# A change to a kernel

A Trainium2 kernel in raw Bass. Each change is traced through the code before it is run; then its result is given, and at the end why.

## The inputs

The reference program's inputs, by name, type and shape:

~~~text
x: float32 [6250, 128]
src: int32 [206250]
dst: int32 [206250]
edge_type_9: int32 [206250]
L0_gnn_W_msg: float32 [128, 128]
L0_gnn_b_msg: float32 [128]
L0_gnn_edge_embed: float32 [9, 128]
L0_gnn_W_ih: float32 [384, 128]
L0_gnn_W_hh: float32 [384, 128]
L0_gnn_b_ih: float32 [384]
L0_gnn_b_hh: float32 [384]
L1_gnn_fc_weight: float32 [128, 128]
L1_gnn_attn: float32 [1, 1, 128]
L1_gnn_eps: float32 [1]
~~~

## The kernel

This version passes the check below. Parts that the changes do not touch are left out, as marked.

~~~python
from contextlib import ExitStack, contextmanager
import concourse.bass as bass
from concourse import mybir
F32 = mybir.dt.float32
F16 = mybir.dt.float16
BF16 = mybir.dt.bfloat16
I32 = mybir.dt.int32
ALU = mybir.AluOpType
ACT = mybir.ActivationFunctionType
AX = mybir.AxisListType
RMAX = bass.bass_isa.ReduceOp.max
P = 128
CHUNK = 7
NC = 4
GROUP = CHUNK * NC
STEP = 4
# ... lines 17 to 22 stand in the diff
W = 6
CG = P // W
ROWS = CG * W
GB = ROWS // CG
BATCH = 7
RING = 2 * BATCH
CB = 3
LN_EPS = 1e-5
LEAK = 0.2
FAR = 1.0e6
def graph_layers(nc, x, src, dst, edge_type, W_msg, b_msg, edge_embed, W_ih, W_hh, b_ih, b_hh,
                 fc_weight, attn, eps, out):
    N, D = x.shape
    E = src.shape[0]
    NT = edge_embed.shape[0]
    assert D == P and W_ih.shape == (3 * D, D)
    NG = -(-E // (P * GROUP))
    TILES = NG * GROUP
    QN = QUAD * NODES
    NQ = -(-N // QN)
    NTL = NQ * QUAD
    SPANS = -(-N // P)
    NPAD = NTL * NODES
    MAXB = NG * SPANS
    KW = -(-(MAXB + 1) // P)
    GC = NG - 1
    CT = GC * GROUP
    CGN = CT // CG
    NBK = -(-CT // ROWS)
    CTX = NBK * P
    LO = P - NT
    HI = -(-N // LO)
    HW = HI * W
    PW = 3 * D + NT
    XROW = PW + 1
    WIDE = max(NPAD, NTL * D, HI * ROWS, 4 * CTX)
    assert CT == CGN * CG and CGN % 2 == 0 and (2 * CG) % RING == 0 and (2 * CG) % CB == 0
    assert N + P <= NPAD + 1 and HW <= 512 and PW <= 512 and NBK <= 16 and 3 * CTX <= NTL * D
    assert N * 2203 < 2 ** 24 and all(n * 2203 >> 18 == n // LO for n in range(N))
    rows = nc.dram_tensor("rows", [NPAD, 2 * D], F32).ap()
    parts = nc.dram_tensor("parts", [NPAD, 3 * D], BF16).ap()
    first_of = nc.dram_tensor("first_of", [1, P * KW], I32).ap()
    column_of = nc.dram_tensor("column_of", [1, P * KW], I32).ap()
    first_row = nc.dram_tensor("first_row", [1, P * KW], F32).ap()
    dst_rows = nc.dram_tensor("dst_rows", [P, TILES], F32).ap()
    NBT = -(-TILES // P)
    dst_row = nc.dram_tensor("dst_row", [1, NBT * P * P], F32).ap()
    dst_left = nc.dram_tensor("dst_left", [TILES, P], F32).ap()
    with ExitStack() as whole:
        def sb(name, shape, dt, ctx=whole):
            return ctx.enter_context(nc.sbuf_tensor(name, shape, dt))
        def psum(name, shape, dt, ctx):
            return ctx.enter_context(nc.psum_tensor(name, shape, dt))
        def sem(name):
            return whole.enter_context(nc.semaphore(name))
        nodes = sb("nodes", [NODES, NTL, D], F32)
        work = sb("work", [P, WIDE], F32)
        sums = sb("sums", [P, max(NPAD, 4 * CTX)], F32)
        small_rows = sb("small_rows", [P, max(NPAD, HI * D)], F32)
        counts = small_rows[0:NT, :]
        src_tab = sb("src_tab", [P, TILES], I32)
        bodies_i = sb("bodies_i", [P, 1], I32)
        trips_i = sb("trips_i", [P, 1], I32)
        skip_i = sb("skip_i", [P, 1], I32)
        iota_f = sb("iota_f", [P, P], F32)
        ident = sb("ident", [P, P], F32)
        ident_b = sb("ident_b", [P, P], BF16)
        wT = sb("wT", [P, 8, D], F32)
        table = sb("table", [NT, D], F32)
        bih = sb("bih", [P, 3], F32)
        bhh = sb("bhh", [P, 3], F32)
        brz = sb("brz", [P, 2], F32)
        a_all = sb("a_all", [P, D], F32)
        c_x = sb("c_x", [NODES, 1], F32)
        ones = sb("ones", [P, 1], F32)
        rdeg = sb("rdeg", [NODES, NTL], F32)
        stats = sb("stats", [NODES, QUAD, 6], F32)
        moments = sb("moments", [NODES, NTL, 2], F32)
        rstd = sb("rstd", [NODES, NTL], F32)
        dl = sb("dl", [P, GROUP], F32)
        idx = sb("idx", [P, NC, CHUNK], I32)
        chunk_begun = sem("chunk_begun")
        @contextmanager
        def every_body(eng):
            bodies = eng.value_load(bodies_i[0:1, 0:1], min_val=1, max_val=MAXB)
            with eng.Fori(0, bodies) as k:
                yield k
        def node_of(eng, k):
            return eng.value_load(first_of[:, bass.ds(k, 1)], min_val=0, max_val=N - 1)
        def column(eng, k):
            return eng.value_load(column_of[:, bass.ds(k, 1)], min_val=0, max_val=TILES - GROUP)
# ... lines 114 to 121 left out
        with ExitStack() as ph:
# ... lines 123 to 216 left out
            with nc.Block() as block:
# ... lines 218 to 294 left out
                def _(act):
# ... lines 296 to 305 left out
                    act.dma_start(a_all[:], attn.rearrange("a b f -> (a b) f").to_broadcast([P, D])
# ... lines 307 to 337 left out
                def _(pe):
# ... lines 339 to 356 left out
                    for g in range(GB):
                        mm = pe.matmul(small_ps[0:ROWS, 256 + g * NBK:256 + (g + 1) * NBK],
                                       spread_of[0:ROWS, g, :, :].rearrange("p t d -> p (t d)"),
                                       from_head[0:ROWS, :], start=True, stop=True)
                    mm.then_inc(head_summed, 1)
# ... lines 362 to 368 left out
                def _(dve):
                    last = slice(full * GROUP, TILES)
                    dve.memset(tiles_i[:, :, NBK - 1, :], 0).then_inc(tiles_set, 1)
                    dve.memset(src_tab[:, last], 0).then_inc(pads_done, 1)
                    dve.memset(dst_i[:, last], -1).then_inc(pads_done, 1)
                    dve.memset(type_i[:, last], 0).then_inc(pads_done, 1)
# ... lines 375 to 384 left out
                    dve.tensor_scalar(row_i[:, 1:2], row_i[:, 0:1], 43.0, None, ALU.mult).then_inc(coding, 1)
# ... lines 386 to 389 left out
                    dve.scalar_tensor_tensor(out=row_f[:, 1:2], in0=row_i[:, 1:2], scalar=-float(W),
                                             in1=row_f[:, 0:1], op0=ALU.mult, op1=ALU.add).then_inc(coding, 1)
# ... lines 392 to 403 left out
                    dve.tensor_tensor(heads[0:ROWS, :, :],
                                      base_f[0:ROWS, :].unsqueeze(2).to_broadcast([ROWS, NBK, GB]),
                                      head_of[0:ROWS, :, 0].unsqueeze(1).to_broadcast([ROWS, NBK, GB]), ALU.mult
                                      ).then_inc(base_done, 1)
                    dve.tensor_scalar(scaled_i, src_w, 2203.0, None, ALU.mult).then_inc(coding, 1)
# ... lines 409 to 411 left out
                    dve.scalar_tensor_tensor(out=low_f, in0=high_i, scalar=-float(LO), in1=src_w,
                                             op0=ALU.mult, op1=ALU.add).then_inc(low_done, 1)
# ... lines 414 to 423 left out
                    dve.scalar_tensor_tensor(out=code_0, in0=high_i, scalar=float(W), in1=near,
                                             op0=ALU.mult, op1=ALU.add).then_inc(coding, 1)
                    dve.wait_ge(base_done, 3)
                    dve.tensor_tensor(away, near, from_head[0:ROWS, :].unsqueeze(2).to_broadcast(shape), ALU.add
# ... lines 428 to 430 left out
                    dve.scalar_tensor_tensor(out=good, in0=near, scalar=0.0, in1=good, op0=ALU.is_ge, op1=ALU.mult
                                             ).then_inc(coding, 1)
                    dve.wait_ge(coding, 10)
                    dve.scalar_tensor_tensor(out=good, in0=away, scalar=float(P), in1=good, op0=ALU.is_lt,
                                             op1=ALU.mult).then_inc(coding, 1)
                    dve.wait_ge(coding, 11)
                    dve.scalar_tensor_tensor(out=good, in0=away, scalar=0.0, in1=good, op0=ALU.is_ge, op1=ALU.mult
                                             ).then_inc(coding, 1)
                    dve.wait_ge(coding, 12)
                    dve.scalar_tensor_tensor(out=code, in0=code_0, scalar=1.0, in1=good, op0=ALU.add, op1=ALU.mult
# ... lines 441 to 443 left out
                    dve.scalar_tensor_tensor(out=left_f, in0=good, scalar=FAR, in1=dst_w, op0=ALU.mult, op1=ALU.add
                                             ).then_inc(left_done, 1)
                    dve.wait_ge(head_summed, 3)
                    dve.tensor_scalar(column_no[0:ROWS, :, :],
                                      small_ps[0:ROWS, 256:256 + GB * NBK].rearrange("p (g b) -> p b g", b=NBK),
                                      row_f[0:ROWS, 1:2], None, ALU.add)
# ... lines 450 to 457 left out
                    dve.tensor_scalar(far[:], dst_t[:, last], 0.0, FAR, ALU.is_lt, ALU.mult).then_inc(prep, 1)
# ... lines 459 to 464 left out
                    dve.tensor_scalar(ext[0:ROWS, 2 * NG:2 * NG + 1], least[0:ROWS, :], -1.0, 1.0,
                                      ALU.mult, ALU.add)
                    dve.wait_ge(prep, 1)
                    dve.tensor_tensor(far[:], far[:], dst_t[:, last], ALU.add).then_inc(prep, 1)
# ... lines 469 to 472 left out
                    dve.tensor_scalar(ext[:, 0:NG], ext[:, 0:NG], -1.0, None, ALU.mult).then_inc(ext_done, 1)
# ... lines 474 to 478 left out
                    dve.tensor_tensor(table[:], table[:], bmsg[:], ALU.add)
                    dve.tensor_tensor(brz[:], bih[:, 0:2], bhh[:, 0:2], ALU.add)
                    dve.tensor_scalar(c_x[:], c_x[:], 2.0, None, ALU.add)
                    dve.wait_ge(ext_reduced, 1)
                    dve.tensor_scalar(low[:], ext_all[:, 0:NG], -1.0, None, ALU.mult).then_inc(prep, 1)
                    dve.tensor_tensor(span_f[:], ext_all[:, NG:2 * NG], ext_all[:, 0:NG], ALU.add).then_inc(prep, 1)
# ... lines 485 to 489 left out
                    dve.tensor_scalar(nwin[:], win_i[:], 1.0, None, ALU.add).then_inc(prep, 1)
                    dve.wait_ge(prep, 7)
                    dve.tensor_tensor_scan(upto[:], unit[:], nwin[:], 0.0, ALU.mult, ALU.add).then_inc(prep, 1)
# ... lines 493 to 495 left out
                    dve.tensor_copy(bodies_i[:], upto[:, NG - 1:NG])
                    dve.tensor_copy(skip_i[:], upto[:, GC - 1:GC])
                    dve.tensor_tensor(trips_f[:], ext_all[:, 2 * NG:2 * NG + 1], upto[:, GC - 1:GC], ALU.mult
# ... lines 499 to 506 left out
                    dve.tensor_tensor(trips_i[:], trips_f[:], top[:], ALU.add)
                    dve.tensor_copy(last_past[:], past[:, :, NG - 1])
                    dve.tensor_reduce(of_k[:, 0, :], past[:], AX.X, ALU.add).then_inc(prep, 1)
                    dve.tensor_tensor(prod[:], past[:], step[:].unsqueeze(1).to_broadcast(by_body), ALU.mult
                                      ).then_inc(prep, 1)
                    dve.wait_ge(prep, 14)
                    dve.tensor_tensor(past[:], past[:], nwin[:].unsqueeze(1).to_broadcast(by_body), ALU.mult
                                      ).then_inc(prep, 1)
                    dve.tensor_reduce(of_k[:, 1, :], prod[:], AX.X, ALU.add).then_inc(prep, 1)
                    dve.wait_ge(prep, 15)
                    dve.tensor_reduce(of_k[:, 2, :], past[:], AX.X, ALU.add).then_inc(prep, 1)
                    dve.wait_ge(prep, 17)
                    dve.tensor_tensor(of_k[:, 2, :], k_f[:], of_k[:, 2, :], ALU.subtract).then_inc(prep, 1)
                    dve.tensor_scalar(of_k[:, 1, :], of_k[:, 1, :], low[:, 0:1], None, ALU.add).then_inc(prep, 1)
                    dve.wait_ge(prep, 19)
                    dve.scalar_tensor_tensor(out=first_k[:], in0=of_k[:, 2, :], scalar=float(P), in1=of_k[:, 1, :],
                                             op0=ALU.mult, op1=ALU.add).then_inc(prep, 1)
                    dve.tensor_scalar(column_ki[:], of_k[:, 0, :], float(NG - 1), float(GROUP), ALU.min, ALU.mult
# ... lines 525 to 530 left out
                    dve.scalar_tensor_tensor(out=first_k[:], in0=last_past[:], scalar=FAR, in1=first_k[:],
                                             op0=ALU.mult, op1=ALU.add).then_inc(tables_done, 1)
        with layer0 as ph:
# ... lines 534 to 542 left out
            got = sb("got0", [P, NC, CHUNK, D], F32, ph)
# ... lines 544 to 552 left out
            sum_ps = psum("sum_ps", [P, 512], F32, ph)
# ... lines 554 to 565 left out
            added = sem("added0")
# ... lines 567 to 572 left out
            dl_done = sem("dl_done0")
            hot_done = sem("hot_done0")
            hot_cast = sem("hot_cast")
            summed = sem("summed0")
# ... lines 577 to 581 left out
            def every_left(eng):
                trips = eng.value_load(trips_i[0:1, 0:1], min_val=1, max_val=2 * MAXB)
                with eng.Fori(0, trips) as k:
                    yield k
            with nc.Block() as block:
                @block.sync
                def _(sp):
# ... lines 589 to 594 left out
                    body, bodies, tmp = (sp.alloc_register(f"{name}_left") for name in ("body", "bodies", "tmp"))
                    sp.reg_mov(body, sp.value_load(skip_i[0:1, 0:1], min_val=1, max_val=MAXB))
                    sp.reg_mov(bodies, sp.value_load(bodies_i[0:1, 0:1], min_val=1, max_val=MAXB))
                    with every_left(sp) as k:
                        at_body = sp.snap(body, min_val=0, max_val=P * KW - 1)
# ... lines 600 to 608 left out
                        for c in range(NC):
                            sp.wait_ge(summed, NC * k + c + 1)
# ... lines 611 to 613 left out
                        sp.reg_alu(body, body, 1, op=ALU.add)
                        sp.reg_alu(tmp, body, bodies, op=ALU.is_lt)
                        sp.reg_alu(body, body, tmp, op=ALU.mult)
                    sp.wait_ge(nodes_in, 16 * ((ft > 0) + (fr > 0)))
                @block.gpsimd
                def _(pool):
# ... lines 620 to 622 left out
                    with every_left(pool) as k:
                        for c in range(NC):
                            pool.wait_ge(idx_in[c], 16 * k + 16)
                            pool.sem_inc(chunk_begun, 1)
                            for i in range(CHUNK):
                                pool.indirect_dma_start(
                                    got[:, c, i, :], None, x,
# ... lines 630 to 632 left out
                def _(dve):
                    def columns_of(g, h):
                        dve.tensor_copy(now[:, h, :, :], tab[:, :, bass.ds(CG * g, CG)]).then_inc(now_done, 1)
                    def add_group(g, at):
                        dve.wait_ge(posted, g + 3)
                        dve.wait_ge(added, 2 * g + 2)
                        dve.tensor_tensor(sums[:, bass.ds(at, P)], sums[:, bass.ds(at, P)], out_ps[:, 0:P], ALU.add
                                          ).then_inc(added, 1)
                        dve.tensor_tensor(counts[:, bass.ds(at, P)], counts[:, bass.ds(at, P)],
                                          out_ps[0:NT, P:2 * P], ALU.add).then_inc(added, 1)
# ... lines 643 to 646 left out
                    def base_of(g):
                        return dve.value_load(base_i[:].rearrange("o b g -> o (b g)")[:, bass.ds(g, 1)],
                                              min_val=0, max_val=N - 1)
# ... lines 650 to 677 left out
                    dve.sem_inc(added, 2)
# ... lines 679 to 689 left out
                    with every_left(dve) as k:
                        dve.wait_ge(body_in, 64 * k + 64)
                        dve.wait_ge(hot_done, NC * k + 1)
                        dve.tensor_scalar(dl[:], dst_now[:], first_now[:], None, ALU.subtract).then_inc(dl_done, 1)
                        dve.sem_inc(body_begun, 1)
                        at = dve.value_load(at_now[0:1, 0:1], min_val=0, max_val=N - 1)
                        for c in range(NC):
                            n = NC * k + c
                            if c == 0:
                                dve.wait_ge(dl_done, k + 1)
                            dve.wait_ge(summed, n + NC - 1)
# ... lines 701 to 712 left out
                        dve.wait_ge(added, 2 * CGN + 2 * k + 2)
                        dve.tensor_tensor(sums[:, bass.ds(at, P)], sums[:, bass.ds(at, P)], acc_s[:, 0, :], ALU.add
                                          ).then_inc(added, 1)
                        dve.tensor_tensor(counts[:, bass.ds(at, P)], counts[:, bass.ds(at, P)], acc_s[0:NT, 1, :],
                                          ALU.add).then_inc(added, 1)
                @block.scalar
                def _(act):
# ... lines 720 to 744 left out
                    with every_left(act) as k:
# ... lines 746 to 748 left out
                        act.wait_ge(summed, NC * k + NC + NC)
                        act.wait_ge(added, 2 * CGN + 2 * k + 2)
                        act.copy(acc_s[:, 0, :], sum_ps[:, 0:P])
                        act.copy(acc_s[0:NT, 1, :], cnt_ps[0:NT, 0:P]).then_inc(drained, 1)
                @block.tensor
                def _(pe):
                    def apply(g, h, b0, b1):
                        for b in range(b0, b1):
                            mm = pe.matmul(span_ps[0:ROWS, h, 0:PW], cols_sb[:, h, b, :], x_parts[:, b, 0:PW],
                                           start=(b == 0), stop=(b == HI - 1))
                            if b == HI - 1:
                                mm.then_inc(applied, 1)
# ... lines 761 to 763 left out
                    def post(g, h):
                        pe.wait_ge(s_copied, g + 3)
                        pe.wait_ge(place_done, g + 1)
                        pe.wait_ge(added, 2 * g + 2)
# ... lines 768 to 790 left out
                    pe.sem_inc(summed, NC)
# ... lines 792 to 798 left out
                    with every_left(pe) as k:
                        for c in range(NC):
# ... lines 801 to 804 left out
                            for i in range(CHUNK):
# ... lines 806 to 808 left out
                                mm = pe.matmul(sum_ps[:, 0:P], got[:, c, i, :], hot[:, c % 2, i, :],
                                               start=(n == 0), stop=(n == GROUP - 1))
                            mm.then_inc(summed, 1)
        with ExitStack() as ph:
            msg = sb("msg", [P, QN], F32, ph)
            r_s = sb("r_s", [P, QN], F32, ph)
# ... lines 815 to 842 left out
            with nc.Block() as block:
# ... lines 844 to 884 left out
                def _(act):
# ... lines 886 to 896 left out
                    for q in range(NQ):
# ... lines 898 to 901 left out
                        act.activation(r_s[:], r_ps[:, 0:QN], ACT.Sigmoid, bias=brz[:, 0:1]).then_inc(r_done, 1)
                        act.wait_ge(gates, 3 * q + 6)
                        act.wait_ge(y_done, 4 * q + 4)
                        act.activation(z_s[:], z_ps[:, 0:QN], ACT.Sigmoid, bias=brz[:, 1:2]).then_inc(z_done, 1)
# ... lines 906 to 913 left out
                def _(dve):
# ... lines 915 to 925 left out
                    for q in range(NQ):
# ... lines 927 to 929 left out
                        dve.scalar_tensor_tensor(out=t_s[:], in0=h_ps[:, 0:QN], scalar=bhh[:, 2:3], in1=r_s[:],
                                                 op0=ALU.add, op1=ALU.mult).then_inc(pre_done, 1)
                        dve.wait_ge(pre_done, 2 * q + 3)
                        dve.tensor_tensor(t_s[:], t_s[:], i_ps[:, 0:QN], ALU.add).then_inc(pre_done, 1)
# ... lines 934 to 939 left out
                        dve.tensor_tensor(d_s[:], d_s[:], z_s[:], ALU.mult).then_inc(y_done, 1)
                        dve.wait_ge(y_done, 4 * q + 6)
                        dve.tensor_tensor(d_s[:], d_s[:], n_s[:], ALU.add).then_inc(y_done, 1)
                        dve.wait_ge(y_done, 4 * q + 7)
                        dve.tensor_tensor(work[:, cols], work[:, cols], d_s[:], ALU.add).then_inc(y_done, 1)
# ... lines 945 to 947 left out
                    dve.tensor_scalar(rstd[:], moments[:, :, 1], LN_EPS, None, ALU.add).then_inc(spread, 1)
# ... lines 949 to 961 left out
        with ExitStack() as ph:
# ... lines 963 to 986 left out
            with nc.Block() as block:
                @block.vector
                def _(dve):
                    for q in range(NQ + 2):
# ... lines 991 to 996 left out
                        if q < NQ:
                            for t in range(q * QUAD, (q + 1) * QUAD):
                                dve.tensor_scalar(nodes[:, t, :], nodes[:, t, :], moments[:, t, 0:1],
                                                  rstd[:, t:t + 1], ALU.subtract, ALU.mult).then_inc(normed, 1)
# ... lines 1001 to 1012 left out
                def _(pe):
                    pe.sem_inc(p_done, 2)
                    for q in range(NQ):
# ... lines 1016 to 1031 left out
                        for i in range(QUAD):
                            mm = pe.matmul(p_ps[:, b, i, :], f_s[:, b, i * NODES:(i + 1) * NODES], wT[:, 1, :],
                                           start=True, stop=True)
                        mm.then_inc(p_done, 1)
# ... lines 1036 to 1078 left out
        with ExitStack() as ph:
            got = sb("got1", [P, NS, STEP, 2 * D], F32, ph)
            whot = sb("whot", [P, NS, STEP, P], F32, ph)
            hot_t = sb("hot_t", [P, NS, STEP * P], BF16, ph)
            dst_b = work[:, 0:NS * STEP * P].rearrange("p (c e) -> p c e", c=NS)
            apart1 = sb("apart1", [P, STEP * P], BF16, ph)
            idx1 = sb("idx1", [P, NS, STEP], I32, ph)
# ... lines 1086 to 1093 left out
            l_s = sb("l_s", [P, STEP, D], F32, ph)
            r_s = sb("r_s1", [P, STEP, D], F32, ph)
            pr_s = sb("pr_s", [P, STEP, D], F32, ph)
            q_s = sb("q_s", [P, NS, STEP], F32, ph)
            e_s = sb("e_s", [P, NS, STEP], F32, ph)
            gate_s = sb("gate_s", [P, NS, STEP], F32, ph)
            eg_s = sb("eg_s", [P, NS, STEP], F32, ph)
            w_s = sb("w_s", [P, NS, STEP], F32, ph)
            er_ps = psum("er_ps", [P, NS, STEP * D], F32, ph)
            sum_ps = psum("sum_ps1", [P, 512], F32, ph)
# ... lines 1104 to 1112 left out
            er_done = sem("er_done")
            q_done = sem("q_done")
            gate_done = sem("gate_done")
            s_done = sem("s_done")
            leaked = sem("leaked")
            l_done = sem("l_done")
            e_done = sem("e_done")
            eg_done = sem("eg_done")
            w_done = sem("w_done")
            dl_done = sem("dl_done1")
            whot_done = sem("whot_done")
            summed = sem("summed1")
            zeros_set = sem("zeros_set")
            added = sem("added1")
            body_begun = sem("body_begun1")
            LATE = 2
            with nc.Block() as block:
                @block.sync
                def _(sp):
                    def load_first(k):
                        sp.dma_start(first_t[:], first_row[:, bass.ds(k, 1)].to_broadcast([P, 1])).then_inc(first_in, 16)
                    def load_dst(c, col):
                        sp.dma_start(dst_b[:, c, :],
                                     dst_row[:, bass.ds(col * P + c * STEP * P, STEP * P)].to_broadcast([P, STEP * P])
                                     ).then_inc(dst_in[c], 16)
                    def load_idx(c, col):
                        sp.dma_start(idx1[:, c, :], src_tab[:, bass.ds(col + c * STEP, STEP)]).then_inc(idx_in[c], 16)
                    def load_window(h, at):
                        sp.dma_start(win[:, h, :, :].rearrange("p s f -> p (s f)"), parts[bass.ds(at, P), :]
                                     ).then_inc(win_in[h], 16)
                    col = column(sp, 0)
                    load_first(0)
                    for c in range(NS):
                        load_idx(c, col)
                        load_dst(c, col)
                    at_first = node_of(sp, 0)
                    for h in range(2):
                        load_window(h, at_first)
                    with every_body(sp) as k:
                        sp.wait_ge(less_done, k + 1)
                        sp.sem_inc(body_begun, 1)
                        load_first(k + 1)
                        col = column(sp, k)
                        sp.wait_ge(dl_done, k + 1)
                        sp.sem_inc(body_begun, 1)
                        sp.dma_start(dl_in[:], dst_rows[:, bass.ds(col, GROUP)]).then_inc(body_in, 16)
                        sp.dma_start(first_dl[:], first_row[:, bass.ds(k, 1)].to_broadcast([P, 1])).then_inc(body_in, 16)
                        sp.dma_start(at_now[0:1, 0:1], first_of[:, bass.ds(k, 1)]).then_inc(body_in, 16)
                        col_next = column(sp, k + 1)
                        at_next = node_of(sp, k + 1)
                        for c in range(NS):
                            if c in (0, HALF + 1):
                                sp.wait_ge(er_done, NS * k + (HALF if c == 0 else NS) + 1)
                                sp.sem_inc(body_begun, 1)
                                load_window(c > 0, at_next)
                            sp.wait_ge(apart_done, NS * k + c + 1)
                            sp.sem_inc(body_begun, 1)
                            load_dst(c, col_next)
                            sp.wait_ge(gathered[c], 16 * STEP * k + 16 * STEP)
                            sp.sem_inc(body_begun, 1)
                            load_idx(c, col_next)
                        sp.sem_inc(body_begun, 1)
                    bodies = sp.value_load(bodies_i[0:1, 0:1], min_val=1, max_val=MAXB)
                    sp.wait_ge(first_in, bodies * 16 + 16)
                    for h in range(2):
                        sp.wait_ge(win_in[h], bodies * 16 + 16)
                    for c in range(NS):
                        sp.wait_ge(dst_in[c], bodies * 16 + 16)
                        sp.wait_ge(idx_in[c], bodies * 16 + 16)
                    sp.sem_inc(body_begun, 1)
                @block.gpsimd
                def _(pool):
                    with every_body(pool) as k:
                        for c in range(NS):
                            pool.wait_ge(idx_in[c], 16 * k + 16)
                            pool.sem_inc(chunk_begun, 1)
                            pool.wait_ge(summed, NS * k + c + 1)
                            pool.sem_inc(chunk_begun, 1)
                            for i in range(STEP):
                                pool.indirect_dma_start(
# ... lines 1193 to 1211 stand in the diff
                                          sum_ps[:, 0:P], ALU.add).then_inc(added, 1)
# ... lines 1213 to 1269 stand in the diff
                    def match(c, k):
                        m = NS * k + c
                        act.wait_ge(dst_in[c], 16 * k + 16)
                        act.wait_ge(less_done, k + 1)
                        act.wait_ge(hot_done, m + 1)
                        act.activation(apart1[:], dst_b[:, c, :], ACT.Abs, bias=less[:]).then_inc(apart_done, 1)
                        act.wait_ge(apart_done, m + 1)
# ... lines 1277 to 1288 stand in the diff
                        act.wait_ge(dst_in[c], 16)
                        act.wait_ge(less_done, 1)
                        act.wait_ge(hot_done, c + 1)
                        act.activation(apart1[:], dst_b[:, c, :], ACT.Abs, bias=less[:]).then_inc(apart_done, 1)
                        act.wait_ge(apart_done, c + 1)
                        act.activation(hot_t[:, c, :], apart1[:], ACT.Relu, scale=-1.0, bias=one1[:]
                                       ).then_inc(hot_done, 1)
                    with every_body(act) as k:
                        for c in range(NS):
                            n = NS * k + c
                            act.wait_ge(q_done, n + 1)
                            act.activation(gate_s[:, c, :], q_s[:, c, :], ACT.Sigmoid).then_inc(gate_done, 1)
                            act.wait_ge(s_done, n + 1)
                            act.activation(r_s[:], er_ps[:, c, :].rearrange("p (i f) -> p i f", f=D), ACT.Copy,
                                           scale=LEAK).then_inc(leaked, 1)
# ... lines 1304 to 1311 stand in the diff
                        m = NS * k + c
                        if c in (0, HALF):
                            pe.wait_ge(win_in[c > 0], 16 * k + 16)
                        pe.wait_ge(hot_done, m + 2)
                        for i in range(STEP):
                            for part in range(3):
                                mm = pe.matmul(er_ps[:, c, i * D:(i + 1) * D], hot_t[:, c, i * P:(i + 1) * P],
                                               win[:, int(c >= HALF), part, :], start=(part == 0), stop=(part == 2))
                        mm.then_inc(er_done, 1)
                    def sum_rows(c, n):
                        pe.wait_ge(whot_done, n + 3)
                        for i in range(STEP):
                            mm = pe.matmul(sum_ps[:, 0:P], got[:, c, i, D:2 * D], whot[:, c, i, :],
                                           start=(c == 0 and i == 0), stop=(c == NS - 1 and i == STEP - 1))
                        mm.then_inc(summed, 1)
                    pe.sem_inc(er_done, 1)
# ... lines 1328 to 1344 stand in the diff
        with ExitStack() as ph:
            mean_s = sb("mean_s", [NODES, QUAD, D], F32, ph)
            m_ps = psum("m_ps", [NODES, 2, QUAD, D], F32, ph)
            m_turned = sem("m_turned")
            steps = sem("steps")
            spread = sem("spread1")
            finished = sem("finished")
            stored = sem("stored")
            finished_pool = sem("finished_pool")
            S = 2 + 2 * QUAD
            HERE = NTL * 3 // 4 // QUAD * QUAD + QUAD if NQ > 4 else NTL
            def normalise(eng, tiles, done):
                for t in tiles:
                    eng.tensor_scalar(nodes[:, t, :], nodes[:, t, :], moments[:, t, 0:1], rstd[:, t:t + 1],
                                      ALU.subtract, ALU.mult).then_inc(done, 1)
            with nc.Block() as block:
                @block.tensor
                def _(pe):
                    for q in range(NQ):
                        if q >= 2:
                            pe.wait_ge(steps, S * (q - 2) + 2)
                        for i in range(QUAD):
                            tile = q * QUAD + i
                            t = pe.transpose(m_ps[:, q % 2, i, :], sums[:, tile * NODES:(tile + 1) * NODES], ident[:])
                        t.then_inc(m_turned, 1)
                @block.scalar
                def _(act):
                    act.wait_ge(spread, 1)
                    act.activation(rstd[:], rstd[:], ACT.Sqrt).then_inc(spread, 1)
                @block.vector
                def _(dve):
                    dve.sem_inc(steps, 1)
                    for q in range(NQ):
                        t = slice(q * QUAD, (q + 1) * QUAD)
                        dve.wait_ge(m_turned, q + 1)
                        dve.wait_ge(steps, S * q + 1)
                        dve.tensor_tensor(mean_s[:], m_ps[:, q % 2, :, :],
                                          rdeg[:, t].unsqueeze(2).to_broadcast([NODES, QUAD, D]), ALU.mult
                                          ).then_inc(steps, 1)
                        dve.wait_ge(steps, S * q + 2)
                        dve.scalar_tensor_tensor(out=nodes[:, t, :], in0=nodes[:, t, :], scalar=c_x[:],
                                                 in1=mean_s[:], op0=ALU.mult, op1=ALU.add).then_inc(steps, 1)
                        dve.wait_ge(steps, S * q + 3)
                        for i in range(QUAD):
                            dve.bn_stats(stats[:, i, :], nodes[:, q * QUAD + i, :]).then_inc(steps, 1)
                        for i in range(QUAD):
                            dve.wait_ge(steps, S * q + 4 + i)
                            dve.bn_aggr(moments[:, q * QUAD + i, :], stats[:, i, :]).then_inc(steps, 1)
                    dve.wait_ge(steps, S * NQ + 1)
                    dve.tensor_scalar(rstd[:], moments[:, :, 1], LN_EPS, None, ALU.add).then_inc(spread, 1)
                    dve.wait_ge(spread, 2)
                    dve.reciprocal(rstd[:], rstd[:]).then_inc(spread, 1)
                    dve.wait_ge(spread, 3)
                    dve.sem_inc(spread, 1)
                    normalise(dve, range(0, HERE), finished)
                @block.gpsimd
                def _(pool):
                    pool.wait_ge(spread, 4)
                    normalise(pool, range(HERE, NTL), finished_pool)
                @block.sync
                def _(sp):
                    n = 0
                    starts = sorted(range(0, ft, 4), key=lambda t: t - (HERE if t >= HERE else 0))
                    for at in starts:
                        m = min(4, ft - at)
                        if at >= HERE:
                            sp.wait_ge(finished_pool, at - HERE + m)
                        else:
                            sp.wait_ge(finished, at + m)
                        sp.dma_start(out[at * NODES:(at + m) * NODES, :].rearrange("(t p) f -> p t f", p=NODES),
                                     nodes[:, at:at + m, :]).then_inc(stored, 16)
                        n += 1
                    if fr:
                        if ft >= HERE:
                            sp.wait_ge(finished_pool, ft - HERE + 1)
                        else:
                            sp.wait_ge(finished, ft + 1)
                        sp.dma_start(out[ft * NODES:N, :], nodes[0:fr, ft, :]).then_inc(stored, 16)
                        n += 1
                    sp.wait_ge(stored, 16 * n)
# ... lines 1425 to 1441 left out
~~~

## The check

Each version is built for the chip and then run in the instruction-level simulator with its race detector on. The run must end, and the outputs must be finite and agree with the reference within bounds. A version can fail by a data race, a semaphore race, a deadlock, NaN or inf, wrong values, a read of memory that it has not written, or a refusal by the build. The simulator fills memory that was never written with NaN and refuses most reads of bytes that still belong to an earlier tile.

## Change 1, to the kernel above

~~~diff
--- before.py
+++ after.py
@@ -17,6 +17,7 @@
 NS = GROUP // STEP
 EXPAND = 5
 TURN = 6
+FLUSH = 2
 HALF = 3
 NODES = P
 QUAD = 4
@@ -1193,19 +1194,33 @@
                                     got[:, c, i, :], None, rows,
                                     bass.IndirectOffsetOnAxis(ap=idx1[:, c, i:i + 1], axis=0)
                                 ).then_inc(gathered[c], 16)
-                            if c in (HALF - 1, NS - 2):
-                                pool.wait_ge(summed, NS * k + NS + (HALF if c > HALF else 0))
-                                pool.sem_inc(chunk_begun, 1)
+                            pool.wait_ge(er_done, NS * k + c + FLUSH + 2)
+                            pool.sem_inc(chunk_begun, 1)
                 @block.vector
                 def _(dve):
                     def weigh(c, n):
-                        dve.wait_ge(w_done, n + 2)
-                        dve.wait_ge(summed, n + 1)
+                        dve.wait_ge(w_done, n + 3)
                         for i in range(STEP):
                             at = c * STEP + i
                             m = dve.tensor_scalar(whot[:, c, i, :], iota_f[:], dl[:, at:at + 1], w_s[:, c, i:i + 1],
                                                   ALU.is_equal, ALU.mult)
                         m.then_inc(whot_done, 1)
+                    def er_of(c):
+                        return er_ps[:, c, :].rearrange("p (i f) -> p i f", f=D)
+                    def larger(c, n):
+                        dve.wait_ge(leaked, n + 2)
+                        dve.tensor_tensor(l_s[:], r_s[:], er_of(c), ALU.max).then_inc(l_done, 1)
+                    def score(c, n):
+                        dve.wait_ge(l_done, n + 3)
+                        for i in range(STEP):
+                            mm = dve.tensor_tensor_reduce(l_s[:, i, :], l_s[:, i, :], a_all[:], 1.0, 0.0,
+                                                          ALU.mult, ALU.add, e_s[:, c, i:i + 1])
+                        mm.then_inc(e_done, 1)
+                    def gated(c, n):
+                        dve.wait_ge(gate_done, n + 2)
+                        dve.wait_ge(e_done, n + 2)
+                        dve.tensor_tensor(eg_s[:, c, :], e_s[:, c, :], gate_s[:, c, :], ALU.mult
+                                          ).then_inc(eg_done, 1)
                     def add_body(at, k):
                         dve.wait_ge(summed, NS * k + NS)
                         dve.tensor_tensor(sums[:, bass.ds(at, P)], sums[:, bass.ds(at, P)],
@@ -1213,57 +1228,59 @@
                     dve.memset(got[:, NS - LATE:NS, :, D:2 * D], 0.0).then_inc(zeros_set, 1)
                     dve.memset(whot[:, NS - LATE:NS, :, :], 0.0).then_inc(zeros_set, 1)
                     dve.memset(sums[:, 0:NPAD], 0.0).then_inc(zeros_set, 1)
-                    dve.memset(w_s[:, NS - 1, :], 0.0).then_inc(zeros_set, 1)
+                    dve.memset(w_s[:], 0.0).then_inc(zeros_set, 1)
+                    dve.memset(gate_s[:, NS - 1, :], 0.0).then_inc(zeros_set, 1)
+                    dve.memset(r_s[:], 0.0).then_inc(zeros_set, 1)
+                    dve.memset(er_ps[:, NS - 1, :], 0.0).then_inc(zeros_set, 1)
                     dve.memset(one1[:], 1.0).then_inc(zeros_set, 1)
                     dve.tensor_tensor_reduce(pr_s[:, 0, :], ident[:], iota_f[:], -1.0, 0.0,
                                              ALU.mult, ALU.add, pos[:]).then_inc(zeros_set, 1)
                     dve.memset(dl[:], -1.0).then_inc(dl_done, 1)
-                    dve.wait_ge(zeros_set, 6)
+                    dve.wait_ge(zeros_set, 9)
                     dve.wait_ge(dl_done, 1)
                     dve.sem_inc(w_done, 1)
-                    dve.sem_inc(whot_done, 1)
-                    dve.sem_inc(l_done, LATE)
+                    dve.sem_inc(leaked, 1)
+                    dve.sem_inc(gate_done, 1)
+                    dve.sem_inc(l_done, 1)
                     before, now = dve.alloc_register("before"), dve.alloc_register("now")
                     dve.reg_mov(before, 0)
                     dve.reg_mov(now, 0)
                     with every_body(dve) as k:
                         for c in range(NS):
                             n = NS * k + c
-                            el = got[:, c, :, 0:D]
-                            er = er_ps[:, c, :].rearrange("p (i f) -> p i f", f=D)
+                            el, er = got[:, c, :, 0:D], er_of(c)
                             dve.wait_ge(gathered[c], 16 * STEP * k + 16 * STEP)
                             dve.wait_ge(er_done, n + 2)
                             for i in range(STEP):
                                 mm = dve.tensor_tensor_reduce(pr_s[:, i, :], el[:, i, :], er[:, i, :], 1.0, 0.0,
                                                               ALU.mult, ALU.add, q_s[:, c, i:i + 1])
                             mm.then_inc(q_done, 1)
-                            dve.wait_ge(q_done, n + 1)
-                            dve.tensor_tensor(er, el, er, ALU.add).then_inc(s_done, 1)
-                            if c == 1:
+                            larger((c - 1) % NS, n - 1)
+                            if c == LATE:
                                 dve.wait_ge(body_in, 48 * k + 48)
-                                dve.wait_ge(whot_done, n + 1)
+                                dve.wait_ge(whot_done, n)
                                 dve.sem_inc(body_begun, 1)
                                 dve.reg_mov(now, dve.value_load(at_now[0:1, 0:1], min_val=0, max_val=N - 1))
                                 dve.tensor_scalar(dl[:], dl_in[:], first_dl[:], None, ALU.subtract
                                                   ).then_inc(dl_done, 1)
-                                dve.wait_ge(dl_done, k + 2)
-                            weigh((c - 1) % NS, n - 1)
-                            dve.wait_ge(leaked, n + 1)
-                            dve.tensor_tensor(l_s[:], r_s[:], er, ALU.max).then_inc(l_done, 1)
-                            dve.wait_ge(l_done, n + 1 + LATE)
-                            for i in range(STEP):
-                                mm = dve.tensor_tensor_reduce(l_s[:, i, :], l_s[:, i, :], a_all[:], 1.0, 0.0,
-                                                              ALU.mult, ALU.add, e_s[:, c, i:i + 1])
-                            mm.then_inc(e_done, 1)
-                            if c == LATE:
+                            dve.wait_ge(q_done, n + 1)
+                            dve.tensor_tensor(er, el, er, ALU.add).then_inc(s_done, 1)
+                            if c == LATE + 1:
                                 add_body(dve.snap(before, min_val=0, max_val=N - 1), k)
                                 dve.reg_mov(before, now)
-                            dve.wait_ge(gate_done, n + 1)
-                            dve.wait_ge(e_done, n + 1)
-                            dve.tensor_tensor(eg_s[:, c, :], e_s[:, c, :], gate_s[:, c, :], ALU.mult
-                                              ).then_inc(eg_done, 1)
+                            score((c - 1) % NS, n - 1)
+                            if c == LATE:
+                                dve.wait_ge(dl_done, k + 2)
+                            dve.wait_ge(summed, n + 1)
+                            weigh((c - 2) % NS, n - 2)
+                            gated((c - 1) % NS, n - 1)
                     bodies = dve.value_load(bodies_i[0:1, 0:1], min_val=1, max_val=MAXB)
-                    weigh(NS - 1, bodies * NS - 1)
+                    last = bodies * NS - 1
+                    larger(NS - 1, last)
+                    score(NS - 1, last)
+                    weigh(NS - 2, last - 1)
+                    gated(NS - 1, last)
+                    weigh(NS - 1, last)
                     add_body(dve.snap(before, min_val=0, max_val=N - 1), bodies)
                 @block.scalar
                 def _(act):
@@ -1277,12 +1294,15 @@
                         act.wait_ge(er_done, m - TURN + 1)
                         act.activation(hot_t[:, c, :], apart1[:], ACT.Relu, scale=-1.0, bias=one1[:]
                                        ).then_inc(hot_done, 1)
+                    def weight(c, n):
+                        act.wait_ge(eg_done, n + 2)
+                        act.activation(w_s[:, c, :], eg_s[:, c, :], ACT.Sigmoid).then_inc(w_done, 1)
                     def offset(k):
                         act.wait_ge(first_in, 16 * k + 16)
                         act.wait_ge(apart_done, NS * k)
                         act.activation(less[:], first_t[:], ACT.Identity, scale=-1.0, bias=pos[:]).then_inc(less_done, 1)
                     act.sem_inc(hot_done, 1)
-                    act.wait_ge(zeros_set, 6)
+                    act.wait_ge(zeros_set, 9)
                     act.wait_ge(first_in, 16)
                     act.activation(less[:], first_t[:], ACT.Identity, scale=-1.0, bias=pos[:]).then_inc(less_done, 1)
                     for c in range(TURN):
@@ -1304,8 +1324,9 @@
                             if c == 1:
                                 offset(k + 1)
                             match((c + TURN) % NS, k + (c + TURN) // NS)
-                            act.wait_ge(eg_done, n + 1)
-                            act.activation(w_s[:, c, :], eg_s[:, c, :], ACT.Sigmoid).then_inc(w_done, 1)
+                            weight((c - 1) % NS, n - 1)
+                    bodies = act.value_load(bodies_i[0:1, 0:1], min_val=1, max_val=MAXB)
+                    weight(NS - 1, bodies * NS - 1)
                 @block.tensor
                 def _(pe):
                     def expand(c, k):
@@ -1328,17 +1349,19 @@
                     pe.sem_inc(summed, NS - LATE)
                     for c in range(EXPAND):
                         expand(c, 0)
-                    pe.wait_ge(zeros_set, 6)
+                    pe.wait_ge(zeros_set, 9)
                     pe.matmul(sum_ps[:, 0:P], got[:, NS - LATE, 0, D:2 * D], whot[:, NS - LATE, 0, :],
                               start=True, stop=False)
                     with every_body(pe) as k:
                         for c in range(NS):
                             n = NS * k + c
-                            if c == LATE:
-                                pe.wait_ge(added, k + 1)
-                            sum_rows((c - LATE) % NS, n - LATE)
                             pe.wait_ge(l_done, n + 1)
                             expand((c + EXPAND) % NS, k + (c + EXPAND) // NS)
+                            if c == LATE + 1:
+                                pe.wait_ge(added, k + 1)
+                                sum_rows(0, n - LATE - 1)
+                            if c != LATE:
+                                sum_rows((c - LATE) % NS, n - LATE)
                     bodies = pe.value_load(bodies_i[0:1, 0:1], min_val=1, max_val=MAXB)
                     for c in range(NS - LATE, NS):
                         sum_rows(c, bodies * NS - NS + c)
~~~

### Trace

1. Hunks in order.
 - `FLUSH = 2` is a new constant.
 - Pool: two waits on `summed` go. After every chunk's gathers comes `pool.wait_ge(er_done, NS * k + c + FLUSH + 2)`.
 - `weigh`: it waits `w_done` at n + 3 and loses its `summed` wait. `er_of`, `larger`, `score` and `gated` are new helpers over `er_ps`, `r_s`, `l_s`, `e_s`, `gate_s`, `eg_s`.
 - DVE prologue: memsets of all `w_s`, `gate_s[:, 6]`, `r_s` and `er_ps[:, 6]`. The `zeros_set` target is 9. Starting increments are `w_done`, `leaked`, `gate_done` and `l_done` at 1 each, with none for `whot_done`.
 - DVE loop: `larger`, `score` and `gated` run one chunk late, `weigh` two late. `dl` moves to c = 2, `add_body` to c = 3. A drain of five calls follows.
 - ACT: `weight` runs one chunk late, with one call after the loop.
 - PE: `expand` precedes `sum_rows`. `sum_rows(0)` moves from c = 2 to c = 3.

2. Constants: NS = 7, STEP = 4, EXPAND = 5, TURN = 6, HALF = 3, LATE = 2. `zeros_set` increments are got, whot, sums, w_s, gate_s, r_s, er_ps, one1 and pos, which is 9. The waits on DVE, ACT and PE all say 9.

3. Pool pacing. `er_done` starts at 1, so chunk m's expand brings m + 2; the wait n + 4 asks for chunk n + 2. Chunks 0 to 4 are expanded in the PE prologue, chunk 5 at PE n = 0 on `l_done` 1. In a middle trip, chunk n + 2 is expanded at PE n - 3, which needs `larger(n - 5)` and so gather n - 5, already issued. At the last n, PE reaches chunk n + 2 at n - 3, since the loop expands five ahead. Its next-body window, dst and hot inputs are loaded by SP during the current body. No cycle appears here.

4. `l_done` and the er banks. `l_done` is 1 at the start, `larger(-1)` makes 2, and `larger(m)` makes m + 3. PE waits n + 1, hence `larger(n - 2)`, then writes bank (n + 5) % 7 = (n - 2) % 7. That is the bank just freed. Bank 6 is first written at PE n = 1 on `l_done` 2, after the memset and `larger(-1)`. No er bank conflict.

5. Other counts.
 - `leaked(m)` is m + 2 and `larger(n - 1)` waits n + 1.
 - `e_done` after `score(m)` is m + 2 and `gated(n - 1)` waits n + 1.
 - `gate_done(m)` is m + 2.
 - `eg_done` after `gated(m)` is m + 2; `weight(n - 1)` waits n + 1.
 - `w_done` after `weight(m)` is m + 3; `weigh(n - 2)` waits n + 1.
 - `whot_done`: `weigh(-2)` gives 1, `weigh(m)` gives m + 3, as `sum_rows` expects.

 In each mixed-engine semaphore DVE's starting increment precedes ACT's first. ACT's first on `leaked`, `gate_done` and `w_done` follow DVE's `s_done`, `q_done` and `eg_done`, all later in DVE's program. No semaphore race.

6. Is single-buffered `r_s` overwritten early? ACT's copy for n waits `s_done` n + 1, and the add that raises it is issued after `larger(n - 1)`. The Trainium skill describes VectorE as a strict FIFO whose next operation does not start until the pipe empties, with held and unheld exceptions. The printed code itself signals only the last of four DVE writes in `score` and `weigh`. This is weaker than the old explicit `l_done` wait, but the read precedes that add on the same queue. It is kept as a minor doubt.

7. `dl` and registers. At c = 2, `whot_done >= n` means `weigh(n - 3)` = chunk 7k - 1, the last user of the old `dl`. The new `dl` is awaited at k + 2 before `weigh(n - 2)` = chunk 7k. `now` changes at c = 2, `before` is used at c = 3 and then replaced. The addresses stay right.

8. The sum bank. `sum_rows(m)` brings `summed` to m + 8. `add_body(k)` waits 7k + 7, so chunk 7k - 1, summed at PE c = 1. PE skips c = 2. At c = 3 it waits `added` k + 1, then does `sum_rows(0, 7k)` and `sum_rows(1, 7k + 1)`. Order and `start` flags are right. DVE's c = 3 wait needs only PE c = 1, so no deadlock. The PE tail sums chunks 5 and 6.

9. Reuse of `whot`. In the loop, `summed >= n + 1` means chunk n - 7 is done, while `weigh(n - 2)` reuses the slot of chunk n - 9. The drain's `weigh(5, last - 1)` and `weigh(6, last)` reuse slots of last - 8 and last - 7, both covered by the wait at n = last. Steady state and tail hold.

10. The first trip needs its own look, because 5 of `summed` come from `pe.sem_inc(summed, NS - LATE)` and stand for no work. At n = 0 DVE runs `weigh((c - 2) % NS, n - 2)` = `weigh(5, -2)` and writes `whot[:, 5, 0..3, :]`. Who else touches slot 5? `sum_rows(5, -2)` waits `whot_done` 1 and follows that write. The opening matmul is another reader: `pe.matmul(sum_ps[:, 0:P], got[:, NS - LATE, 0, D:2 * D], whot[:, NS - LATE, 0, :], start=True, stop=False)` reads `whot[:, 5, 0, :]`, after waiting only `zeros_set` 9.

11. Does something order that read before the DVE write? DVE's waits up to `weigh(5, -2)` are:
 - `zeros_set` 9 and `dl_done` 1, its own;
 - `gathered[0]` 64, from pool, whose gates are `idx_in[0]` and `summed >= 1`;
 - `er_done` 2, from `expand(0)`, which PE issues before the opening matmul;
 - `leaked` 1, its own;
 - `q_done` 1 and `l_done` 2, its own;
 - `summed >= 1`, met by the increment of 5 made before any expand;
 - `w_done` 1, its own.

 None follows the opening matmul. PE may still be in `expand(1)` to `expand(4)`, which wait on ACT's `match` results and on `win_in[1]`, while DVE proceeds.

12. Was this pair present before? The old trip n = 0 ran `weigh((c - 1) % NS, n - 1)` = slot 6, and the matmul reads slot 5 only. Old slot 5 was first rewritten for chunk 5, behind `summed` 6, which followed `sum_rows(5, -2)`. The new two-chunk lag moves the first dummy write onto the slot the opening matmul reads. The bytes written are zero again (dl = -1), so values are unharmed, but the accesses are unordered.

13. The remaining dummy data is finite: `score(-1)` gives 0 from zeros, `gated(-1)` gives 0, and `weight(-1)` gives 0.5 in `w_s[:, 6]`, which dl = -1 cancels. Gather into `got[:, 5]` waits `summed` 6, after the opening matmul. Post-loop waits (`leaked` last + 2, `eg_done` last + 2, `w_done` last + 3) are all reachable.

14. Weighing: steady state, tail, banks and counts close. One fault stands on the first trip: DVE's write of `whot[:, 5, 0, :]` in `weigh(5, -2)` against PE's opening read of the same bytes, with no semaphore path between them. It should be reported as a data race. The doubt left is whether the detector sees the pair when the matmul happens to finish first.

Verdict before the run: it fails with a data race (chance of passing: 15 in 100).

### Result

The version failed with a data race.

~~~text
RaceCondition: Single-core race (core 0)
READ(whot) without proper synchronization with prior op WRITE(whot) which is DVE instruction #4124, but this READ is only synchronized with DVE instructions through #4104.
Prior Instruction I-4111 : DVE TensorScalarPtr wait:S[w_done]>=R[DVE_tmp_4098] out=[dt.float32@whot_set+2560:[[3584, 128], [1, 128]]] in=[dt.float32@iota_f_set:[[128, 128], [1, 128]], dt.float32@dl_set+20:[[28, 128], [1, 1]], dt.float32@w_s_set+20:[[28, 128], [1, 1]]] op0=AluOpType.is_equal reverse0=False op1=AluOpType.mult reverse1=False apply_transpose=False is_tensor_scalar_addr=False is_scalar_tensor_tensor=False is_tensor_tensor_scan=False negate_second_output=False 
Current Instruction I-4642 :  PE Matmult wait:S[zeros_set]>=9 out=[dt.float32@sum_ps1_set:[[512, 128], [1, 128]]] in=[dt.float32@whot_set+2560:[[3584, 128], [1, 128]], dt.float32@got1_set+5248:[[7168, 128], [1, 128]]] start_tensor_calc=True stop_tensor_calc=False tile_size=(128, 128) tile_position=(0, 0) 
~~~

## Trying a fix

Steps 10 to 12 of the trace found this fault. I-4111 writes `whot_set+2560`, which is 5 * 4 * 128, slot 5, with `dl_set+20` and `w_s_set+20`: `weigh(5, -2)`. I-4642 is the opening matmul, ordered only through DVE #4104, short of the write's #4124.

~~~diff
--- before.py
+++ after.py
@@ -1348,9 +1348,9 @@
                     pe.sem_inc(er_done, 1)
                     pe.sem_inc(summed, NS - LATE)
-                    for c in range(EXPAND):
-                        expand(c, 0)
                     pe.wait_ge(zeros_set, 9)
                     pe.matmul(sum_ps[:, 0:P], got[:, NS - LATE, 0, D:2 * D], whot[:, NS - LATE, 0, :],
                               start=True, stop=False)
+                    for c in range(EXPAND):
+                        expand(c, 0)
                     with every_body(pe) as k:
                         for c in range(NS):
~~~

With the opening matmul ahead of the expands, `expand(0)` raises `er_done` to 2 only after that read, since matmuls complete in program order. DVE waits for `er_done` 2 before `weigh(5, -2)`, so the pair is ordered. The earlier `zeros_set` 9 wait needs only DVE's prologue, and ACT waits for it before the first match anyway, so no cycle arises. No count changes, and `sum_ps` shares no bank with `er_ps`. A second hidden fault is the main risk. Chance of passing: 86 in 100.

The patched version passed the check.

The run confirms that the moved matmul removes the reported race and hides no second fault from this check; the patched version was not run on a chip. The patch is a cure. It adds no wait: the opening expands now stand behind one matmul and its `zeros_set` wait, and their `hot_done` counts already follow ACT's wait for `zeros_set` 9. A semaphore raised by the opening matmul and awaited by DVE before its loop would also serve.

## Why change 1 failed

The deciding rule comes from the message: a read must be synchronised with the prior write to its bytes. The order may run either way, and the starting `summed` increment gives none, since it precedes the matmul. Before the change the first dummy `weigh` wrote slot 6, and slot 5 was first rewritten behind `summed` 6, after the matmul.

On a chip (not run) values should survive: I-4111 writes finite data, and `got[:, 5, :, D:2 * D]` stays zero until `summed` 6, so the product is zero either way. Only the checker objects.

The trace in hindsight. The verdict was right, for the right cause. Steps 10 and 11 decided it, by seeing that `summed` 1 stands for no work and that the opening matmul waits only for `zeros_set` 9.

Step 11 has a slip: expands 1 to 4 do not wait on "ACT's `match` results"; their `hot_done` increments come from ACT's inline `for c in range(TURN)` loop. Step 3 is true but leaves something out: `larger(n - 5)` runs in DVE's trip n - 4, so it also stands behind the gather of n - 4. That gather is issued too. Neither point changes the argument. The counts `er_done` n + 4, `l_done` m + 3, `summed` m + 8 and `whot_done` m + 3 recompute correctly.

The patched version settles for the detector the doubt in step 6 over `r_s`, which it keeps. The case doubted in step 14 did not arise: the message lists the write as the prior operation and the matmul's read as the current one, so the failing run does not show what the detector does when the matmul finishes first.

To carry over. When a pipeline stage is delayed by one more chunk, recompute which ring slot its first dummy trip writes. Then look for an order between that write and every prologue access to the slot by another engine. A starting increment raised before the access gives none.
